# A change to a kernel

A Trainium2 kernel in raw Bass. Each change is traced through the code before it is run; then its result is given, and at the end why.

## The kernel

This version passes the check below. Parts that the changes do not touch are left out, as marked.

~~~python
import concourse.bass as bass
from concourse import mybir
from contextlib import ExitStack
F32 = mybir.dt.float32
ALU = mybir.AluOpType
ACT = mybir.ActivationFunctionType
AX = mybir.AxisListType
NB = 4
IMG, PATCH = 224, 4
GRID = IMG // PATCH
TOK = GRID * GRID + 1
D = 128
C = 128
STEPS = -(-TOK // C)
# ... lines 15 to 20 stand in the diff
SUB = 32
SUBS = D // SUB
EPS = 1e-5
# ... lines 24 to 31 left out
def need(engine, semaphore, value):
    if not isinstance(value, int) or value > 0:
        engine.wait_ge(semaphore, value)
def apart(engine):
    engine.nop(nofuse=True)
def vit_tower(nc, x, tok_WT, tok_b, tok_cls, projections, biases, taps_kvq, norm_w, WoT, bo, gfc1_wT, gfc1_b, gfc2_wT, gfc2_b, W1, b1, W2, b2, ln_g, ln_b,
              tv_W1, tv_b1, tv_W2, tv_b2, tv_ln_g, tv_ln_b, out):
    ctx = ExitStack()
    with ctx:
        def sb(name, shape, dt=F32):
            return ctx.enter_context(nc.sbuf_tensor(name, shape, dt))
# ... lines 43 to 54 left out
        We = sb("We", [D, D])
        SA = sb("SA", [D, 516])
        SB = sb("SB", [D, 512])
# ... lines 58 to 61 left out
        h1buf = sb("h1buf", [D, NB, STEPS, C])
        hn_dram = nc.dram_tensor("hn_kept", (NB, D, STEPS, C), F32).ap()
# ... lines 64 to 70 stand in the diff
            offset[0] += n
            t = work[:, at:at + n]
            if len(shape) == 2:
                return t.rearrange("p (a c) -> p a c", a=shape[0])
            if len(shape) == 3:
                return t.rearrange("p (a b c) -> p a b c", a=shape[0], b=shape[1])
# ... lines 77 to 83 stand in the diff
        kvg = [tile(NB * 3 * D, NB, 3 * D) for _ in range(3)]
        kT = [tile(NB * D, NB, D) for _ in range(2)]
        qT = [tile(NB * D, NB, D) for _ in range(2)]
        decay_g = tile(NB * C + 2 * NB)
        decay = decay_g[:, 0:NB * C].rearrange("p (b c) -> p b c", b=NB)
        glast = decay_g[0:1, NB * C:NB * C + 2 * NB]
        cdecay = tile(NB * C, NB, C)
        Bm = [tile(NB * C, NB, C) for _ in range(2)]
        Pm = [tile(NB * C, NB, C) for _ in range(2)]
        kd = [tile(NB * D, NB, D) for _ in range(2)]
# ... lines 94 to 101 left out
        X = [tile(NB * C, NB, C) for _ in range(2)]
# ... lines 103 to 121 left out
        logit = sb("logit", [D, 8])
        expo = sb("expo", [D, 8])
        expo1 = sb("expo1", [D, 8])
        ab = sb("ab", [D, 8])
        ab0 = sb("ab0", [D, NB])
        ssq = sb("ssq", [D, NB])
        ssk = sb("ssk", [D, NB])
        kn2 = sb("kn2", [D, NB])
        rk2 = sb("rk2", [D, NB])
        cneg = sb("cneg", [D, NB])
# ... lines 132 to 134 left out
        qn2e = [sb(f"qn2e{i}", [D, NB]) for i in range(2)]
# ... lines 136 to 145 left out
        bank = [ctx.enter_context(nc.psum_tensor(f"bank{i}", [D, 512], F32)) for i in range(8)]
        blk_ps, X_ps = bank[0][:, 0:256], bank[0][:, 256:512]
        def by4(t):
            return t[:, :].rearrange("p (b c) -> p b c", b=NB)
# ... lines 150 to 157 left out
        Wc = pro[:, 1664:1664 + D]
        wmean = pro[:, 1792:1793]
        wsum = pro[:, 1794:1795]
# ... lines 161 to 167 left out
        selA = pro[0:TAPS, 4800:4800 + D]
        selB = pro[0:TAPS, 4930:4930 + D]
# ... lines 170 to 173 left out
        xt_in = [sem("xt_in0"), sem("xt_in1")]
# ... lines 175 to 179 left out
        zeroed = sem("zeroed")
        con = sem("con")
        taps_ps = sem("taps_ps")
        taps_kept = sem("taps_kept")
        Wc_ready = sem("Wc_ready")
        WcT_ps = sem("WcT_ps")
        WcT_ready = sem("WcT_ready")
# ... lines 187 to 190 left out
        pro_dve = sem("pro_dve")
# ... lines 192 to 195 left out
        h0_ps = sem("h0_ps")
# ... lines 197 to 199 left out
        var1e_ready = sem("var1e_ready")
        rstd1_ready = sem("rstd1_ready")
        r_out = sem("r_out")
        r_row_ps = sem("r_row_ps")
        r_row_ready = sem("r_row_ready")
        rrows_set = sem("rrows_set")
        rrows_in = sem("rrows_in")
        hist_ready = sem("hist_ready")
        xs_ready = sem("xs_ready")
        xs_shifted = sem("xs_shifted")
        kvg_ps = sem("kvg_ps")
        kvg_ready = sem("kvg_ready")
        logit_ready = sem("logit_ready")
        expo_ready = sem("expo_ready")
        expo1_ready = sem("expo1_ready")
        ab_ready = sem("ab_ready")
# ... lines 216 to 221 left out
        decay_ready = sem("decay_ready")
        glast_ready = sem("glast_ready")
        ssk_ready = sem("ssk_ready")
        kn2_ready = sem("kn2_ready")
        rk2_ready = sem("rk2_ready")
        cneg_ready = sem("cneg_ready")
        knorm_ready = sem("knorm_ready")
# ... lines 229 to 231 left out
        cdecay_ready = sem("cdecay_ready")
        kd_ready = sem("kd_ready")
        kk_ps = sem("kk_ps")
        kq_ps = sem("kq_ps")
        B_ready = sem("B_ready")
        P_ready = sem("P_ready")
        qrows_ps = sem("qrows_ps")
        ssq_ready = sem("ssq_ready")
        qn2_ready = sem("qn2_ready")
# ... lines 241 to 264 left out
        dm_ps = sem("dm_ps")
        state_ready = sem("state_ready")
        so2_ready = sem("so2_ready")
        ovar_ready = sem("ovar_ready")
        oscale_ready = sem("oscale_ready")
        og_ready = sem("og_ready")
        ogT_ps = sem("ogT_ps")
        ogT_ready = sem("ogT_ready")
# ... lines 273 to 282 left out
        relu_ready = sem("relu_ready")
# ... lines 284 to 287 left out
        def on(j, lag):
            return not isinstance(j, int) or 0 <= j + lag < STEPS
        first, last = -2, STEPS + 1
# ... lines 291 to 294 left out
        LE, LF, LI, LC, LH = 2, 1, 0, -1, -2
        TV_FROM = 2
        block = ctx.enter_context(nc.Block())
        def row1(v):
            return v.rearrange("(a n) -> a n", a=1)
# ... lines 300 to 307 stand in the diff
        later_sp = [(nat[:, 0, :], WoT[:, :]), (nw_col, col1(norm_w))]
        later_act = [(nat[:, 1, :], gfc1_wT[:, :]), (gfc1_bc[:, :], col1(gfc1_b))]
        W_IN = 16 * (len(later_sp) + len(later_act))
        ffn = make_ffn(nc, ctx, sb, sem, work, locals())
        @block.sync
        def _(sp):
# ... lines 314 to 318 left out
            sp.dma_start(bo_rows[:, :], bo.partition_broadcast(D)).then_inc(bo_in, 16)
# ... lines 320 to 322 left out
            def body(j, par):
# ... lines 324 to 330 stand in the diff
                    s = j + LH
                    sp.wait_ge(hn_ready, s + 1)
                    sp.dma_start(hn_dram[:, :, bass.ds(s, 1), :].rearrange("b p s c -> p b (s c)"), hn).then_inc(hn_out, 16)
# ... lines 334 to 346 stand in the diff
                    sp.dma_start(hnT_dram[:, :, bass.ds(s, 1), :].rearrange("b p s c -> p b (s c)"), hnT).then_inc(hnT_out, 16)
                if on(j, LF):
                    s = j + LF
# ... lines 350 to 354 left out
                    sp.dma_start(g_raw[s % 2][:, 0:NB], g_dram[s, 0:NB * C].rearrange("(b t) -> t b", b=NB), allow_slow_non_contiguous=True).then_inc(g_in[s % 2], 16)
                    sp.dma_start(g_raw[s % 2][:, NB:3 * NB], g_dram[s, NB * C:NB * C + 2 * NB].partition_broadcast(D)).then_inc(g_in[s % 2], 16)
            iterations(body)
# ... lines 358 to 367 stand in the diff
            nc.scalar.activation(gate_sums[:, 0, :], ones[:, 0:NB], ACT.Silu)
            act.wait_ge(taps_ps, 1)
            for t, i in ((cwA, 0), (cwB, 4), (cbs, 2)):
                ins = nc.scalar.copy(t, bank[i][:, 0:384])
            ins.then_inc(taps_kept, 1)
            act.wait_ge(gate_ps, 1)
# ... lines 374 to 401 stand in the diff
                    act.wait_ge(gs_ready, s + 1)
                    need(act, o_ready, s)
# ... lines 404 to 413 stand in the diff
                    ins.then_inc(ssk_ready, 1)
                    act.wait_ge(q_ps, s + 1)
                    need(act, qm_ps, s - 1)
                    nc.scalar.activation(qT[p], by4(bank[4]), ACT.Silu).then_inc(qT_ready, 1)
                if on(j, LE):
                    s = j + LE
                    act.wait_ge(r_row_ps, s + 1)
# ... lines 421 to 427 stand in the diff
                    need(act, qn2_ready, s)
                    for b in range(NB):
                        ins = nc.scalar.activation(sq_q[:, b, :], by4(bank[1])[:, b, :], ACT.Square, accum_out=ssq[:, b:b + 1])
                    ins.then_inc(ssq_ready, 1)
                    act.wait_ge(kT_ps, s + 1)
                    nc.scalar.copy(kT[p], by4(bank[3])).then_inc(kT_ready, 1)
# ... lines 434 to 446 left out
                if on(j, LI):
                    s = j + LI
                    act.wait_ge(Y5ps_done, s + 1)
                    nc.scalar.copy(Y[32:64, :, 0:32], by32(bank[1])[32:64]).then_inc(Y5_ready, 1)
# ... lines 451 to 454 left out
                if on(j, LF):
                    s = j + LF
                    act.wait_ge(decay_ready, s + 1)
                    act.wait_ge(cneg_ready, s + 1)
                    need(act, P_ready, s)
                    need(act, kd_ready, s)
                    for b in range(NB):
                        ins = nc.scalar.activation(cdecay[:, b, :], decay[:, b, :], ACT.Copy, scale=cneg[:, b:b + 1])
                    ins.then_inc(cdecay_ready, 1)
                if on(j, LE):
                    s = j + LE
# ... lines 466 to 472 stand in the diff
                    nc.scalar.copy(X[par][0:64, :, 64:128], by64(X_ps)[0:64]).then_inc(X6_ready, 1)
                if on(j, LC):
# ... lines 475 to 477 left out
                    nc.scalar.copy(ogT, by4(bank[7])).then_inc(ogT_ready, 1)
                if on(j, LH):
                    s = j + LH
                    act.wait_ge(gf_ps, s + 1)
                    n = LAST if s == STEPS - 1 else C
                    for b in range(NB):
# ... lines 484 to 489 stand in the diff
        def _(pool):
# ... lines 491 to 496 left out
            nc.gpsimd.affine_select(out=ident[:, :], in_=ones[:, :], pattern=[[-1, D]], compare_op=ALU.is_equal,
                                    fill=0.0, base=0, channel_multiplier=1).then_inc(con, 1)
            pool.wait_ge(con, 1)
            nc.gpsimd.affine_select(out=not_first[:, :], in_=ones[:, 0:NB], pattern=[[0, NB]], compare_op=ALU.is_gt,
                                    fill=0.0, base=0, channel_multiplier=1)
# ... lines 502 to 508 stand in the diff
                nc.gpsimd.affine_select(out=t[:, 64:128], in_=ones[0:TAPS, 0:64], pattern=[[0, 64]],
                                        compare_op=ALU.is_equal, fill=0.0, base=-high, channel_multiplier=1)
# ... lines 511 to 517 stand in the diff
                for i, k in enumerate(MASKED):
# ... lines 519 to 521 left out
                    nc.gpsimd.affine_select(out=v, in_=v, pattern=[[-2 * m, n], [0, m]], compare_op=ALU.is_ge,
                                            fill=0.0, base=-m, channel_multiplier=1).then_inc(con, 1)
                pool.wait_ge(con, 2 + len(MASKED))
                for i, k in enumerate(MASKED):
# ... lines 526 to 528 left out
                    nc.gpsimd.affine_select(out=v, in_=v, pattern=[[2 * m, n], [0, m]], compare_op=ALU.is_ge,
                                            fill=0.0, base=2 * m - 1, channel_multiplier=-1).then_inc(con, 1)
            def body(j, par):
                p = 1 - par
                if on(j, LE):
# ... lines 534 to 545 stand in the diff
                    need(pool, rstd2_ready, s)
                    apart(pool)
                    nc.gpsimd.tensor_scalar(var2e[:, :], mv2[:, :, 1], EPS, None, ALU.add).then_inc(var2e_ready, 1)
# ... lines 549 to 551 left out
                if on(j, LE):
# ... lines 553 to 556 left out
                    nc.gpsimd.tensor_scalar(var1e[:, :], mv1[:, :, 1], EPS, None, ALU.add).then_inc(var1e_ready, 1)
# ... lines 558 to 590 left out
        def _(dve):
            nc.vector.memset(We[:, :], 0.0).then_inc(We_zero, 1)
# ... lines 593 to 596 left out
            nc.vector.memset(xs[0], 0.0)
            nc.vector.memset(xs[1], 0.0)
            for t in X:
                nc.vector.memset(t, 0.0)
            nc.vector.memset(Y, 0.0)
            nc.vector.memset(state, 0.0).then_inc(zeroed, 1)
# ... lines 603 to 617 stand in the diff
                kv, q = bank[5][:, 0:256], bank[5][:, 256:384]
                nc.vector.tensor_tensor(SA[:, 0:256], cwA[:, 0:256], kv, ALU.mult).then_inc(pro_dve, 1)
                nc.vector.tensor_tensor(SA[:, 386:514], cwA[:, 256:384], q, ALU.mult).then_inc(pro_dve, 1)
                dve.wait_ge(pro_dve, 3)
                nc.vector.tensor_tensor(SA[:, 0:256], cbs[:, 0:256], SA[:, 0:256], ALU.add)
                nc.vector.tensor_tensor(SB[:, 0:256], cwB[:, 0:256], kv, ALU.mult)
                dve.wait_ge(pro_dve, 4)
                nc.vector.tensor_tensor(SA[:, 386:514], cbs[:, 256:384], SA[:, 386:514], ALU.add)
                nc.vector.tensor_tensor(SB[:, 384:512], cwB[:, 256:384], q, ALU.mult).then_inc(folded, 1)
            def output_weights():
                dve.wait_ge(con, 2)
                nc.vector.tensor_reduce(ident32[:, :], ident[:, :].rearrange("p (r c) -> p c r", r=SUBS), AX.X, ALU.add).then_inc(pro_dve, 1)
# ... lines 630 to 632 left out
                dve.wait_ge(pro_dve, 5)
# ... lines 634 to 644 left out
            def body(j, par):
# ... lines 646 to 686 left out
                if on(j, LI):
# ... lines 688 to 690 left out
                    nc.vector.tensor_tensor(gs[par][:, :], g_raw[par][:, 0:NB], g_raw[par][:, 2 * NB:3 * NB], ALU.mult).then_inc(gs_ready, 1)
                grow(1)
                if on(j, LH):
# ... lines 694 to 703 left out
                    apart(dve)
                    for b in range(NB):
                        ins = nc.vector.bn_aggr(mv2[:, b, :], stats2[:, b, :])
                    ins.then_inc(mv2_ready, 1)
# ... lines 708 to 714 stand in the diff
                if j == first:
                    center_weights()
                if on(j, LE):
                    s = j + LE
                    def keep_h0():
# ... lines 720 to 722 left out
                        nc.vector.tensor_tensor(h, by4(bank[1]), bo_rows[:, :].unsqueeze(1).broadcast_to([D, NB, D]), ALU.add).then_inc(h0_kept, 1)
                    dve.wait_ge(h0_ps, s + 1)
# ... lines 725 to 753 left out
                if on(j, LF):
                    s = j + LF
                    dve.wait_ge(expo_ready, s + 1)
                    need(dve, ab_ready, s)
                    nc.vector.tensor_scalar(expo1[:, :], expo[:, :], 1.0, None, ALU.add).then_inc(expo1_ready, 1)
                    dve.wait_ge(expo1_ready, s + 1)
                    need(dve, glast_ready, s)
                    nc.vector.reciprocal(ab[:, :], expo1[:, :]).then_inc(ab_ready, 1)
# ... lines 762 to 774 stand in the diff
                    dve.wait_ge(vsum_ready, s + 1)
                    need(dve, vt_ready, s)
                    nc.vector.tensor_scalar(vmean[:, :], vsum[:, :], 1.0 / D, None, ALU.mult).then_inc(vmean_ready, 1)
                    dve.wait_ge(knorm_ready, s + 1)
# ... lines 779 to 785 left out
                if on(j, LC):
                    s = j + LC
                    dve.wait_ge(pz_ps, s + 1)
                    dve.wait_ge(QMs_ready, s + 1)
# ... lines 790 to 795 stand in the diff
                    dve.wait_ge(alpha_ps, s + 1)
                    need(dve, g_out, 16 * s)
                    need(dve, cdecay_ready, s)
                    nc.vector.tensor_tensor_scan(decay.rearrange("p b c -> p (b c)"), bank[2][:, :],
                                                 ident4[:, :, :].rearrange("p b c -> p (b c)"), 0.0, ALU.mult, ALU.add).then_inc(decay_ready, 1)
                    dve.wait_ge(decay_ready, s + 1)
                    nc.vector.tensor_copy(glast[:, NB:2 * NB], ab[0:1, 0:NB])
                    nc.vector.tensor_tensor(glast[:, 0:NB], decay[0:1, :, C - 1], ab[0:1, 0:NB], ALU.mult).then_inc(glast_ready, 1)
                if on(j, LC):
                    s = j + LC
# ... lines 806 to 823 stand in the diff
                    s = j + LE
                    dve.wait_ge(rrows_in, 32 * (s + 1))
# ... lines 826 to 832 stand in the diff
                    dve.wait_ge(dm_ps, s + 1)
                    for b in range(NB):
# ... lines 835 to 850 stand in the diff
                                                             ALU.mult, ALU.mult).then_inc(og_ready, 1)
                if on(j, LF):
                    s = j + LF
                    dve.wait_ge(kk_ps, s + 1)
                    dve.wait_ge(cdecay_ready, s + 1)
                    need(dve, blk_ps_done, 6 * (s - 1))
                    nc.vector.tensor_tensor(Bm[p], by4(bank[4]), cdecay, ALU.mult).then_inc(B_ready, 1)
                    dve.wait_ge(B_ready, s + 1)
# ... lines 859 to 864 left out
                    nc.vector.tensor_tensor(Xd[p][:, :, 1:SUB:2], Xd[p][:, :, 1:SUB:2], pairs, ALU.add).then_inc(X_ready, 1)
                    dve.wait_ge(X_ready, 5 * s + 1)
                    nc.vector.transpose(Yd[p].rearrange("p b c -> p (b c)"), Xd[p].rearrange("p b c -> p (b c)")).then_inc(Y_ready, 1)
                if on(j, LF):
                    s = j + LF
# ... lines 870 to 875 stand in the diff
        def _(pe):
# ... lines 877 to 881 left out
            pe.wait_ge(con, 2)
# ... lines 883 to 887 left out
            def fold_weights():
                pe.wait_ge(zeroed, 1)
                pe.wait_ge(Wc_ready, 1)
                tr(bank[3][:, 0:D], Wc, ident[:, :]).then_inc(WcT_ps, 1)
                pe.wait_ge(WcT_ready, 1)
                pe.wait_ge(proj_in, 16 * len(projection))
                for to, at, n in ((0, 0, 256), (256, 384, 128)):
                    mm(bank[5][:, to:to + n], WcT, rhs_all[:, at:at + n], start=True, stop=False)
                    ins = mm(bank[5][:, to:to + n], onehot2, bias_row[:, at:at + n], start=False, stop=True)
                ins.then_inc(fold_ps, 1)
                for to, at, n in ((0, 256, 128), (128, 512, 2)):
                    mm(bank[6][:, to:to + n], WcT, rhs_all[:, at:at + n], start=True, stop=False)
                    ins = mm(bank[6][:, to:to + n], onehot2, bias_row[:, at:at + n], start=False, stop=True)
                ins.then_inc(gate_ps, 1)
            def body(j, par):
                p = 1 - par
                F_, I_, C_, H_, E_ = on(j, LF), on(j, LI), on(j, LC), on(j, LH), on(j, LE)
                s1, s0, c, h, e = j + LF, j + LI, j + LC, j + LH, j + LE
                def level_blocks(k):
                    if not I_:
                        return
                    if k <= 5:
                        pe.wait_ge(Y_ready, 5 * s0 + k)
                    else:
                        pe.wait_ge(Yd_kept, s0 + 1)
                        pe.wait_ge(Y5_ready, s0 + 1)
                        if E_:
                            pe.wait_ge(r_row_ready, e + 1)
                        if C_:
                            need(pe, ogT_ready, c)
                    need(pe, blk_ready, 6 * s0 + k - 1)
                    if k == 1:
                        need(pe, X6_ready, s0)
                    apart(pe)
                    for b in range(NB):
                        if k < 5:
                            for r in range(SUBS):
                                ins = mm(by32(blk_ps)[sub(r), b], Bm[par][sub(r), b, sub(r)], Yd[par][sub(r), b, :], start=True, stop=True)
                        elif k == 5:
                            for r in (0, 64):
                                ins = mm(by32(blk_ps)[r + 32:r + 64, b], Bm[par][r:r + 32, b, r + 32:r + 64],
                                         Yd[par][r:r + 32, b, :], start=True, stop=True)
                        else:
                            ins = mm(by64(bank[7])[64:128, b], Bm[par][0:64, b, 64:128], Y[0:64, b, :], start=True, stop=True)
                    ins.then_inc(blk_ps_done, 1)
                def level_update(k):
                    if not I_:
                        return
                    pe.wait_ge(blk_ready, 6 * s0 + k)
                    if k == 6:
                        pe.wait_ge(X5_ready, s0 + 1)
                        pe.wait_ge(Xd_kept, s0 + 1)
                    apart(pe)
                    if k == 5:
                        if F_:
                            pe.wait_ge(ssq_ready, s1 + 1)
                            apart(pe)
                        for b in range(NB):
                            ins = mm(by32(bank[1])[32:64, b], Xd[par][32:64, b, :], N5[32:64, b, :], start=True, stop=True)
                        ins.then_inc(Y5ps_done, 1)
                    for b in range(NB):
                        if k < 5:
                            for r in range(SUBS):
                                ins = mm(by32(X_ps)[sub(r), b], newblk[k][sub(r), b, :], Xd[par][sub(r), b, :], start=True, stop=True)
                        elif k == 5:
                            for r in (0, 64):
                                ins = mm(by32(X_ps)[r:r + 32, b], N5[r + 32:r + 64, b, :],
                                         Xd[par][r + 32:r + 64, b, :], start=True, stop=True)
# ... lines 956 to 965 stand in the diff
                        ins = mm(by4(bank[5])[:, b, :], kT[p][:, b, :], state[:, b, :], start=True, stop=True)
                    ins.then_inc(km_ps, 1)
                if H_:
                    pe.wait_ge(ogT_ready, h + 1)
                    need(pe, hnT_ready, h)
                    need(pe, o_ready, h + 1)
                    for b in range(NB):
# ... lines 973 to 1020 stand in the diff
                    pe.wait_ge(rstd1_ready, e + 1)
                    need(pe, ogT_ready, c)
                    tr(bank[7][0:NB, 0:C], rstd1[:, :], ident[:, :]).then_inc(r_row_ps, 1)
                level_blocks(4)
                if C_:
# ... lines 1026 to 1030 left out
                level_update(4)
                if F_:
                    pe.wait_ge(qT_ready, s1 + 1)
                    if E_:
                        pe.wait_ge(h0_kept, e + 1)
                    for b in range(NB):
# ... lines 1037 to 1047 stand in the diff
                level_blocks(5)
                if F_:
                    pe.wait_ge(ab0_ready, s1 + 1)
                    need(pe, decay_ready, s1)
                    for b in range(NB):
                        ins = tr(by4(bank[2])[:, b, :], ab0[:, b:b + 1].broadcast_to([D, D]), ident[:, :])
# ... lines 1054 to 1093 left out
def make_ffn(nc, ctx, sb, sem, work, A):
    bank, h1buf, ones = A["bank"], A["h1buf"], A["ones"]
    by4 = A["by4"]
# ... lines 1097 to 1100 left out
    at = [0]
    HALF = GROUP // 2
    def tile(*shape):
        n = 1
        for k in shape:
            n *= k
        t = work[:, at[0]:at[0] + n]
        at[0] += n
        if len(shape) == 2:
            t = t.rearrange("p (a c) -> p a c", a=shape[0])
        if len(shape) == 3:
            t = t.rearrange("p (a b c) -> p a b c", a=shape[0], b=shape[1])
        return t
# ... lines 1114 to 1188 left out
    def row1(v):
        return v.rearrange("(a n) -> a n", a=1)
# ... lines 1191 to 1222 left out
    def sync(sp):
        def fetch(u):
            par = u % 2
            need(sp, hid_ps, FB * (u - 1))
            sp.dma_start(ghT[par][:, :, :], kept(hnT_dram, u)).then_inc(ghT_in[par], 16)
# ... lines 1228 to 1234 stand in the diff
        def store(u):
            par = u % 2
            if u < LASTU:
                sp.wait_ge(y_ready, u + 1)
                b, g = u // GROUPS, u % GROUPS
                dst = out[b, g * (GROUP * C):(g + 1) * (GROUP * C), :].rearrange("(t p) d -> p t d", p=C)
# ... lines 1241 to 1333 left out
        par = LASTU % 2
# ... lines 1335 to 1435 left out
        par = LASTU % 2
# ... lines 1437 to 1444 left out
        mm = nc.tensor.matmul
# ... lines 1446 to 1552 left out
~~~

## The check

Each version is built for the chip and then run in the instruction-level simulator with its race detector on. The run must end, and the outputs must be finite and agree with the reference within bounds. A version can fail by a data race, a semaphore race, a deadlock, NaN or inf, wrong values, a read of memory that it has not written, or a refusal by the build. The simulator fills memory that was never written with NaN and refuses most reads of bytes that still belong to an earlier tile. The race detector takes semaphore waits and drains, with what follows from them, as order. Queue order serves between TensorE's matmuls and transposes, except in the row-tile case below; on another engine it does not order a compute instruction's write after an earlier compute instruction's read, whatever the distance. It also counts as data races, when nothing orders them, two engines on one PSUM bank and 32-partition quadrant, reads included; two matmuls from different row tiles of one tiling mode into one bank and quadrant; and two Pool instructions in which different Q7 cores both read or both write the same 16 partitions, the cores being counted from each operand's start partition. A wait on an engine's compute instruction covers its earlier compute instructions. Most reads of SBUF or PSUM bytes last written under another tensor's name are refused, padding included.

## Change 1, to the kernel above

~~~diff
--- before.py
+++ after.py
@@ -15,6 +15,9 @@
 LAST = TOK - C * (STEPS - 1)
 PIX = 3 * PATCH * PATCH
 KX = PIX + 3
+HALF_ROWS = 64
+UP = slice(HALF_ROWS, HALF_ROWS + KX)
+KV_PARTS = 3
 TAPS = 4
 HIST = TAPS - 1
 MASKED = (1, 2, 3, 4)
@@ -64,7 +67,7 @@
         hnT_dram = nc.dram_tensor("hnT_kept", (NB, D, STEPS, C), F32).ap()
         r_dram = nc.dram_tensor("r_kept", (STEPS, NB, C), F32).ap()
         g_dram = nc.dram_tensor("g_kept", (STEPS, NB * C + 2 * NB), F32).ap()
-        work = sb("work", [D, 25736])
+        work = sb("work", [D, 25744])
         offset = [0]
         def tile(n, *shape):
             at = offset[0]
@@ -77,7 +80,8 @@
             return t
         xt = [tile(NB * C, NB, C) for _ in range(2)]
         XW = HIST + C
-        xs = [tile(NB * XW, NB, XW) for _ in range(2)]
+        XS = XW + 1
+        xs = [tile(NB * XS, NB, XS) for _ in range(2)]
         streams_end = offset[0]
         rrows = tile(NB * C, NB, C)
         prologue_start = offset[0]
@@ -300,8 +304,8 @@
         def col1(v):
             return v.rearrange("(p a) -> p a", a=1)
         embedding = [
-            (We[0:PIX, :], tok_WT[:, :]), (We[PIX:PIX + 1, :], row1(tok_b)),
-            (We[PIX + 2:PIX + 3, :], tok_cls.rearrange("a b p -> (a b) p")),
+            (We[64:64 + PIX, :], tok_WT[:, :]), (We[64 + PIX:64 + PIX + 1, :], row1(tok_b)),
+            (We[64 + PIX + 2:64 + KX, :], tok_cls.rearrange("a b p -> (a b) p")),
         ]
         conv_taps = [(cwT, taps_kvq[:, :]), (cb_row[:, 0:384], row1(biases[514:898]))]
         projection = [(rhs_all[:, 0:514], projections[:, :]), (bias_row[:, 0:514], row1(biases[0:514]))]
@@ -324,7 +328,7 @@
                 s = j + LE + 1
                 if 2 <= s < STEPS:
                     sp.wait_ge(xs_ready, s - 1)
-                    sp.dma_start(xt[s % 2][0:KX], x[:, :, s * C:(s + 1) * C]).then_inc(xt_in[s % 2], 16)
+                    sp.dma_start(xt[s % 2][UP], x[:, :, s * C:(s + 1) * C]).then_inc(xt_in[s % 2], 16)
                 if 0 <= j - TV_FROM < NE:
                     ffn["load_tv"](sp, j - TV_FROM)
                 if on(j, LH):
@@ -334,13 +338,13 @@
                 if on(j, LE):
                     s = j + LE
                     sp.wait_ge(r_row_ready, s + 1)
-                    sp.dma_start(r_dram[s], rrows[64:64 + NB, 0, :]).then_inc(r_out, 16)
+                    sp.dma_start(r_dram[s], rrows[0:NB, 0, :]).then_inc(r_out, 16)
                     sp.wait_ge(r_out, 16 * (s + 1))
                     if s == 0:
                         sp.wait_ge(rrows_set, 1)
                     need(sp, xs_ready, s)
-                    sp.dma_start(rrows[0:PIX + 1], r_dram[s].partition_broadcast(PIX + 1)).then_inc(rrows_in, 16)
-                    sp.dma_start(rrows[PIX + 2:KX], r_dram[s:s + 1]).then_inc(rrows_in, 16)
+                    sp.dma_start(rrows[64:64 + PIX + 1], r_dram[s].partition_broadcast(PIX + 1)).then_inc(rrows_in, 16)
+                    sp.dma_start(rrows[64 + PIX + 2:64 + KX], r_dram[s:s + 1]).then_inc(rrows_in, 16)
                 if on(j, LH):
                     s = j + LH
                     sp.wait_ge(hnT_ready, s + 1)
@@ -358,10 +362,10 @@
             ffn["sync"](sp)
         @block.scalar
         def _(act):
-            act.dma_start(xt[0][0:KX], x[:, :, 0:C]).then_inc(xt_in[0], 16)
+            act.dma_start(xt[0][UP], x[:, :, 0:C]).then_inc(xt_in[0], 16)
             for dst, src in projection:
                 act.dma_start(dst, src).then_inc(proj_in, 16)
-            act.dma_start(xt[1][0:KX], x[:, :, C:2 * C]).then_inc(xt_in[1], 16)
+            act.dma_start(xt[1][UP], x[:, :, C:2 * C]).then_inc(xt_in[1], 16)
             for dst, src in later_act:
                 act.dma_start(dst, src).then_inc(w_in, 16)
             act.wait_ge(ones_set, 1)
@@ -374,28 +378,35 @@
             nc.scalar.copy(SA[0:64, 256:386], bank[6][0:64, 0:130]).then_inc(gate_kept, 1)
             def body(j, par):
                 p = 1 - par
-                def kvg_out(b):
+                def gates_out():
                     if on(j, LF):
                         s = j + LF
-                        act.wait_ge(kvg_ps, NB * s + b + 1)
-                        if b == 0:
-                            need(act, og_ready, NB * (s - 2))
+                        act.wait_ge(kvg_ps, KV_PARTS * s + 1)
+                        need(act, og_ready, NB * (s - 2))
+                        need(act, expo_ready, s)
+                        in_bank2 = bank[2][:, 0:3 * 130].rearrange("p (b c) -> p b c", b=3)
+                        nc.scalar.mul(logit[:, :].rearrange("p (a b) -> p b a", a=2)[:, 0:3, :], in_bank2[:, :, 128:130], -1.0)
+                        nc.scalar.mul(logit[:, 3:8:4], bank[7][:, 256:258], -1.0).then_inc(logit_ready, 1)
+                        nc.scalar.activation(kvg[s % 3][:, 0:3, 256:384], in_bank2[:, :, 0:128], ACT.Silu)
+                        nc.scalar.activation(kvg[s % 3][:, 3, 256:384], bank[7][:, 128:256], ACT.Silu).then_inc(kvg_ready, 1)
+                def kv_out(i):
+                    if on(j, LF):
+                        s = j + LF
+                        act.wait_ge(kvg_ps, KV_PARTS * s + i + 2)
+                        if i == 0:
                             need(act, kd_ready, s - 2)
                             need(act, vt_ready, s - 2)
-                            need(act, expo_ready, s)
-                        ins = nc.scalar.mul(logit[:, b:b + 5:4], bank[4 - b % 2][:, 384:386], -1.0)
-                        if b == NB - 1:
-                            ins.then_inc(logit_ready, 1)
-                        nc.scalar.activation(kvg[s % 3][:, b, :], bank[4 - b % 2][:, 0:384], ACT.Silu).then_inc(kvg_ready, 1)
-                kvg_out(0)
-                kvg_out(1)
+                        nc.scalar.activation(kvg[s % 3][:, 2 * i:2 * i + 2, 0:256], bank[4 - i][:, :].rearrange("p (b c) -> p b c", b=2),
+                                             ACT.Silu).then_inc(kvg_ready, 1)
+                gates_out()
+                kv_out(0)
+                kv_out(1)
                 if on(j, LC):
                     s = j + LC
                     act.wait_ge(z_ps, s + 1)
                     need(act, dm_ps, s)
                     nc.scalar.copy(Zn, by4(bank[5])).then_inc(Zn_ready, 1)
                     nc.scalar.copy(Xd[p], ident32[:, :].unsqueeze(1).broadcast_to([D, NB, SUB])).then_inc(X_reset, 1)
-                kvg_out(2)
                 if on(j, LC):
                     s = j + LC
                     act.wait_ge(qm_ps, s + 1)
@@ -404,10 +415,9 @@
                     for b in range(NB):
                         ins = nc.scalar.activation(QMs[:, b, :], by4(bank[6])[:, b, :], ACT.Copy, scale=gs[p][:, b:b + 1])
                     ins.then_inc(QMs_ready, 1)
-                kvg_out(3)
                 if on(j, LF):
                     s = j + LF
-                    act.wait_ge(kvg_ready, NB * (s + 1))
+                    act.wait_ge(kvg_ready, KV_PARTS * (s + 1))
                     need(act, kn2_ready, s)
                     for b in range(NB):
                         ins = nc.scalar.activation(sq[:, b, :], kvg[s % 3][:, b, 0:D], ACT.Square, accum_out=ssk[:, b:b + 1])
@@ -421,7 +431,7 @@
                     need(act, r_out, 16 * s)
                     if s == 0:
                         act.wait_ge(rrows_set, 1)
-                    nc.scalar.copy(rrows[64:64 + NB, 0, :], bank[7][0:NB, 0:C]).then_inc(r_row_ready, 1)
+                    nc.scalar.copy(rrows[0:NB, 0, :], bank[7][0:NB, 0:C]).then_inc(r_row_ready, 1)
                 if on(j, LF):
                     s = j + LF
                     act.wait_ge(qrows_ps, s + 1)
@@ -466,7 +476,7 @@
                     act.wait_ge(hist_ready, s + 1)
                     act.wait_ge(xs_ready, s + 1)
                     need(act, q_ps, s - 1)
-                    nc.scalar.copy(xs[par][64:64 + KX, :, 1:XW], xs[par][0:KX, :, 0:XW - 1]).then_inc(xs_shifted, 1)
+                    nc.scalar.copy(xs[par][0:KX, :, 1:XS], xs[par][UP, :, 0:XW]).then_inc(xs_shifted, 1)
                 if on(j, LI):
                     s = j + LI
                     act.wait_ge(Xps_done, 6 * s + 6)
@@ -484,6 +494,14 @@
                         ins = nc.scalar.activation(relu_h[:, b, 0:n], by4(bank[1])[:, b, 0:n], ACT.Relu, bias=gfc1_bc[:, 0:1],
                                                    accum_out=gate_sums[:, s, b:b + 1])
                     ins.then_inc(relu_ready, 1)
+                if on(j, LF):
+                    s = j + LF
+                    act.wait_ge(kvg_ready, KV_PARTS * (s + 1))
+                    act.wait_ge(cdecay_ready, s + 1)
+                    need(act, dm_ps, s - 1)
+                    for b in range(NB):
+                        ins = nc.scalar.activation(kd[p][:, b, :], kvg[s % 3][:, b, 0:D], ACT.Copy, scale=cdecay[:, b, C - 1:C])
+                    ins.then_inc(kd_ready, 1)
             iterations(body)
             ffn["scalar"](act)
         @block.gpsimd
@@ -502,7 +520,7 @@
             for b in range(NB):
                 nc.gpsimd.tensor_copy(ident4[:, b, :], ident[:, :])
             nc.gpsimd.memset(rrows, 1.0).then_inc(rrows_set, 1)
-            sel = ((selA, 3, 2), (selB, 1, 0))
+            sel = ((selA, 2, 3), (selB, 0, 1))
             for t, low, high in sel:
                 nc.gpsimd.affine_select(out=t[:, 0:64], in_=ones[0:TAPS, 0:64], pattern=[[0, 64]],
                                         compare_op=ALU.is_equal, fill=0.0, base=-low, channel_multiplier=1)
@@ -511,7 +529,7 @@
             nc.gpsimd.affine_select(out=onehot2.rearrange("p (h c) -> p h c", h=2), in_=ones[0:1, :].rearrange("p (h c) -> p h c", h=2),
                                     pattern=[[0, 2], [1, 64]], compare_op=ALU.is_equal, fill=0.0, base=-(PIX + 1), channel_multiplier=0)
             nc.gpsimd.affine_select(out=onehot1, in_=ones[0:1, :], pattern=[[1, D]],
-                                    compare_op=ALU.is_equal, fill=0.0, base=-(PIX + 1), channel_multiplier=0).then_inc(con, 1)
+                                    compare_op=ALU.is_equal, fill=0.0, base=-(64 + PIX + 1), channel_multiplier=0).then_inc(con, 1)
             pool.wait_ge(con, 2)
             pool.wait_ge(zeroed, 1)
             def level_masks():
@@ -534,12 +552,12 @@
                     s = j + LE
                     if s > 0:
                         pool.wait_ge(xs_ready, s)
+                        pool.wait_ge(xs_shifted, s)
                         need(pool, q_ps, s - 1)
-                        need(pool, xs_shifted, s - 1)
                         apart(pool)
-                        nc.gpsimd.tensor_copy(xs[par][0:KX, :, 0:HIST], xs[p][0:KX, :, C:XW]).then_inc(hist_ready, 1)
+                        nc.gpsimd.tensor_copy(xs[par][:, :, 0:HIST], xs[p][:, :, C:XW]).then_inc(hist_ready, 1)
                     else:
-                        nc.gpsimd.memset(xs[par][0:KX, :, 0:HIST], 0.0).then_inc(hist_ready, 1)
+                        nc.gpsimd.memset(xs[par][:, :, 0:HIST], 0.0).then_inc(hist_ready, 1)
                 if on(j, LH):
                     s = j + LH
                     pool.wait_ge(mv2_ready, s + 1)
@@ -603,15 +621,15 @@
             def center_weights():
                 dve.wait_ge(we_in, 16 * len(embedding))
                 dve.wait_ge(zeroed, 1)
-                nc.vector.tensor_reduce(wsum[0:KX, :], We[0:KX, :], AX.X, ALU.add).then_inc(pro_dve, 1)
+                nc.vector.tensor_reduce(wsum[UP, :], We[UP, :], AX.X, ALU.add).then_inc(pro_dve, 1)
                 dve.wait_ge(pro_dve, 1)
-                nc.vector.tensor_scalar(wmean[0:KX, :], wsum[0:KX, :], 1.0 / D, None, ALU.mult).then_inc(pro_dve, 1)
+                nc.vector.tensor_scalar(wmean[UP, :], wsum[UP, :], 1.0 / D, None, ALU.mult).then_inc(pro_dve, 1)
                 dve.wait_ge(pro_dve, 2)
-                nc.vector.tensor_scalar(Wc[0:KX, :], We[0:KX, :], wmean[0:KX, :], None, ALU.subtract).then_inc(Wc_ready, 1)
+                nc.vector.tensor_scalar(Wc[UP, :], We[UP, :], wmean[UP, :], None, ALU.subtract).then_inc(Wc_ready, 1)
             def fold_weights():
                 dve.wait_ge(WcT_ps, 1)
                 nc.vector.tensor_copy(WcT.rearrange("p (h c) -> p h c", h=2)[:, :, 0:KX],
-                                      bank[3][:, 0:KX].unsqueeze(1).broadcast_to([D, 2, KX])).then_inc(WcT_ready, 1)
+                                      bank[3][:, UP].unsqueeze(1).broadcast_to([D, 2, KX])).then_inc(WcT_ready, 1)
             def fold_taps():
                 dve.wait_ge(fold_ps, 1)
                 dve.wait_ge(taps_kept, 1)
@@ -708,7 +726,7 @@
                 new_blocks(2)
                 if on(j, LI):
                     s = j + LI
-                    dve.wait_ge(kvg_ready, NB * (s + 1))
+                    dve.wait_ge(kvg_ready, KV_PARTS * (s + 1))
                     need(dve, vmean_ready, s)
                     nc.vector.tensor_reduce(vsum[:, :], kvg[s % 3][:, :, D:2 * D], AX.X, ALU.add).then_inc(vsum_ready, 1)
                 grow(2)
@@ -762,13 +780,6 @@
                     dve.wait_ge(ab_ready, s + 1)
                     need(dve, alpha_ps, s)
                     nc.vector.tensor_tensor(ab0[:, :], ab[:, 0:NB], not_first[:, :], ALU.mult).then_inc(ab0_ready, 1)
-                if on(j, LI):
-                    s = j + LI
-                    dve.wait_ge(cdecay_ready, s + 1)
-                    need(dve, dm_ps, s - 1)
-                    for b in range(NB):
-                        ins = nc.vector.tensor_scalar(kd[par][:, b, :], kvg[s % 3][:, b, 0:D], cdecay[:, b, C - 1:C], None, ALU.mult)
-                    ins.then_inc(kd_ready, 1)
                 new_blocks(4)
                 if on(j, LI):
                     s = j + LI
@@ -790,6 +801,19 @@
                     need(dve, og_ready, NB * s)
                     need(dve, so2_ready, s)
                     nc.vector.tensor_tensor(o, by4(bank[6]), QMs, ALU.add).then_inc(o_ready, 1)
+                if on(j, LF):
+                    s = j + LF
+                    dve.wait_ge(kvg_ready, KV_PARTS * (s + 1))
+                    dve.wait_ge(ssk_ready, s + 1)
+                    dve.wait_ge(ab_ready, s + 1)
+                    need(dve, rk2_ready, s)
+                    need(dve, knorm_ready, s)
+                    nc.vector.tensor_scalar(kn2[:, :], ssk[:, :], 1e-24, None, ALU.max).then_inc(kn2_ready, 1)
+                    dve.wait_ge(kn2_ready, s + 1)
+                    nc.vector.reciprocal(rk2[:, :], kn2[:, :]).then_inc(rk2_ready, 1)
+                    dve.wait_ge(rk2_ready, s + 1)
+                    need(dve, cdecay_ready, s)
+                    nc.vector.scalar_tensor_tensor(cneg[:, :], rk2[:, :], -1.0, ab[:, 4:8], ALU.mult, ALU.mult).then_inc(cneg_ready, 1)
                 new_blocks(5)
                 if on(j, LF):
                     s = j + LF
@@ -806,18 +830,6 @@
                     dve.wait_ge(so2_ready, s + 1)
                     need(dve, oscale_ready, s)
                     nc.vector.scalar_tensor_tensor(ovar[:, :], so2[:, :], 1.0 / D, qn2e[p][:, :], ALU.mult, ALU.add).then_inc(ovar_ready, 1)
-                if on(j, LF):
-                    s = j + LF
-                    dve.wait_ge(kvg_ready, NB * (s + 1))
-                    dve.wait_ge(ssk_ready, s + 1)
-                    need(dve, rk2_ready, s)
-                    need(dve, knorm_ready, s)
-                    nc.vector.tensor_scalar(kn2[:, :], ssk[:, :], 1e-24, None, ALU.max).then_inc(kn2_ready, 1)
-                    dve.wait_ge(kn2_ready, s + 1)
-                    nc.vector.reciprocal(rk2[:, :], kn2[:, :]).then_inc(rk2_ready, 1)
-                    dve.wait_ge(rk2_ready, s + 1)
-                    need(dve, cdecay_ready, s)
-                    nc.vector.scalar_tensor_tensor(cneg[:, :], rk2[:, :], -1.0, ab[:, 4:8], ALU.mult, ALU.mult).then_inc(cneg_ready, 1)
                 if j == first:
                     sub_masks()
                 if on(j, LE):
@@ -826,7 +838,7 @@
                     dve.wait_ge(xt_in[par], 16 * (s // 2 + 1))
                     need(dve, q_ps, s - 1)
                     need(dve, hist_ready, s)
-                    nc.vector.tensor_tensor(xs[par][0:KX, :, HIST:XW], rrows[0:KX], xt[par][0:KX, :, :],
+                    nc.vector.tensor_tensor(xs[par][UP, :, HIST:XW], rrows[UP], xt[par][UP, :, :],
                                             ALU.mult).then_inc(xs_ready, 1)
                 if on(j, LC):
                     s = j + LC
@@ -835,16 +847,11 @@
                         ins = nc.vector.scalar_tensor_tensor(state[:, b, :], state[:, b, :], g_raw[p][:, NB + b:NB + b + 1], by4(bank[5])[:, b, :],
                                                              ALU.mult, ALU.add)
                     ins.then_inc(state_ready, 1)
-                if on(j, LF):
-                    s = j + LF
-                    dve.wait_ge(ssq_ready, s + 1)
-                    need(dve, ovar_ready, s - 1)
-                    nc.vector.tensor_scalar(qn2e[p][:, :], ssq[:, :], 1e-24, EPS, ALU.max, ALU.mult).then_inc(qn2_ready, 1)
                 new_blocks(6)
                 if on(j, LC):
                     s = j + LC
                     dve.wait_ge(oscale_ready, s + 1)
-                    dve.wait_ge(kvg_ready, NB * (s + 1))
+                    dve.wait_ge(kvg_ready, KV_PARTS * (s + 1))
                     need(dve, ogT_ps, s)
                     for b in range(NB):
                         nc.vector.scalar_tensor_tensor(og[:, b, :], o[:, b, :], oscale[:, b:b + 1], kvg[s % 3][:, b, 2 * D:3 * D],
@@ -870,6 +877,9 @@
                     dve.wait_ge(kq_ps, s + 1)
                     need(dve, pz_ps, s - 1)
                     nc.vector.tensor_tensor(Pm[p], by4(bank[3]), cdecay, ALU.mult).then_inc(P_ready, 1)
+                    dve.wait_ge(ssq_ready, s + 1)
+                    need(dve, ovar_ready, s - 1)
+                    nc.vector.tensor_scalar(qn2e[p][:, :], ssq[:, :], 1e-24, EPS, ALU.max, ALU.mult).then_inc(qn2_ready, 1)
             iterations(body)
             ffn["vector"](dve)
         @block.tensor
@@ -956,10 +966,42 @@
                         else:
                             ins = mm(by64(X_ps)[0:64, b], N6[64:128, b, :], X[par][64:128, b, 64:128], start=True, stop=True)
                     ins.then_inc(Xps_done, 1)
-                def kvg_rows(b):
-                    t = bank[4 - b % 2]
-                    mm(t[:, 0:386], xs[p][:, b, HIST:XW], SA[:, 0:386], start=True, stop=False)
-                    mm(t[:, 0:256], xs[p][:, b, 1:1 + C], SB[:, 0:256], start=False, stop=True).then_inc(kvg_ps, 1)
+                def kv_rows(b):
+                    if not F_:
+                        return
+                    if b == 0:
+                        pe.wait_ge(xs_ready, s1 + 1)
+                        pe.wait_ge(xs_shifted, s1 + 1)
+                        need(pe, B_ready, s1)
+                    if b == 2:
+                        need(pe, P_ready, s1)
+                    t = bank[4 - b // 2][:, 256 * (b % 2):256 * (b % 2) + 256]
+                    mm(t, xs[p][:, b, HIST:XW], SA[:, 0:256], start=True, stop=False)
+                    ins = mm(t, xs[p][:, b, 1:1 + C], SB[:, 0:256], start=False, stop=True)
+                    if b % 2 == 1:
+                        ins.then_inc(kvg_ps, 1)
+                def gates_and_h0():
+                    if F_:
+                        pe.wait_ge(xs_shifted, s1 + 1)
+                        need(pe, decay_ready, s1)
+                        if C_:
+                            need(pe, ogT_ready, c)
+                    if E_:
+                        pe.wait_ge(xt_in[par], 16 * (e // 2 + 1))
+                        need(pe, relu_ready, h)
+                        if C_:
+                            need(pe, ssq_ready, c + 1)
+                    apart(pe)
+                    for b in range(NB):
+                        if F_:
+                            t = bank[2][:, 130 * b:130 * b + 130] if b < 3 else bank[7][:, 128:258]
+                            gate = mm(t, xs[p][0:KX, b, HIST + 1:XS], SA[0:KX, 256:386], start=True, stop=True)
+                            if b == NB - 1:
+                                gate.then_inc(kvg_ps, 1)
+                        if E_:
+                            ins = mm(by4(bank[1])[:, b, :], xt[par][UP, b, :], We[UP, :], start=True, stop=True)
+                            if b == NB - 1:
+                                ins.then_inc(h0_ps, 1)
                 if C_:
                     need(pe, state_ready, c)
                     for b in range(NB):
@@ -973,48 +1015,31 @@
                         ins = mm(by4(bank[6])[:, b, :], ogT[:, b, :], Wo_T[:, :], start=True, stop=True)
                     ins.then_inc(wo_ps, 1)
                 level_blocks(1)
-                if F_:
-                    pe.wait_ge(xs_ready, s1 + 1)
-                    pe.wait_ge(xs_shifted, s1 + 1)
-                    need(pe, B_ready, s1)
-                    kvg_rows(0)
+                gates_and_h0()
+                if j == first:
+                    fold_weights()
                 level_update(1)
-                if F_:
-                    need(pe, P_ready, s1)
-                    kvg_rows(1)
+                kv_rows(0)
+                kv_rows(1)
+                level_blocks(2)
+                kv_rows(2)
+                level_update(2)
+                kv_rows(3)
                 if C_:
                     pe.wait_ge(Rn_ready, c + 1)
                     pe.wait_ge(X6_ready, c + 1)
                     for b in range(NB):
                         ins = mm(by4(bank[5])[:, b, :], X[p][:, b, :], Rn[:, b, :], start=True, stop=True)
                     ins.then_inc(z_ps, 1)
-                level_blocks(2)
-                if E_:
-                    pe.wait_ge(xt_in[par], 16 * (e // 2 + 1))
-                    need(pe, relu_ready, h)
-                    if C_:
-                        need(pe, ssq_ready, c + 1)
-                    for b in range(NB):
-                        ins = mm(by4(bank[1])[:, b, :], xt[par][0:KX, b, :], We[0:KX, :], start=True, stop=True)
-                    ins.then_inc(h0_ps, 1)
-                if j == first:
-                    fold_weights()
-                level_update(2)
-                if F_:
-                    pe.wait_ge(kvg_ready, NB * s1 + 1)
-                    kvg_rows(2)
+                level_blocks(3)
                 if C_:
                     need(pe, h1_ready, c)
                     for b in range(NB):
                         ins = mm(by4(bank[6])[:, b, :], qT[p][:, b, :], state[:, b, :], start=True, stop=True)
                     ins.then_inc(qm_ps, 1)
-                level_blocks(3)
-                if F_:
-                    pe.wait_ge(kvg_ready, NB * s1 + 2)
-                    kvg_rows(3)
                 level_update(3)
                 if F_:
-                    pe.wait_ge(kvg_ready, NB * s1 + 3)
+                    pe.wait_ge(kvg_ready, KV_PARTS * s1 + 2)
                     mm(bank[4][:, :], SA[:, 386:514], xs[p][:, :, HIST:XW], start=True, stop=False)
                     mm(bank[4][:, :], SB[:, 384:512], xs[p][:, :, 1:1 + C], start=False, stop=True).then_inc(q_ps, 1)
                 if E_:
@@ -1037,11 +1062,12 @@
                         ins = tr(by4(bank[1])[:, b, :], qT[p][:, b, :], ident[:, :])
                     ins.then_inc(qrows_ps, 1)
                 if C_:
+                    pe.wait_ge(kd_ready, c + 1)
                     for b in range(NB):
                         ins = mm(by4(bank[5])[:, b, :], kd[p][:, b, :], Zn[:, b, :], start=True, stop=True)
                     ins.then_inc(dm_ps, 1)
                 if F_:
-                    pe.wait_ge(kvg_ready, NB * s1 + 4)
+                    pe.wait_ge(kvg_ready, KV_PARTS * s1 + 3)
                     for b in range(NB):
                         ins = tr(by4(bank[3])[:, b, :], kvg[s1 % 3][:, b, 0:D], ident[:, :])
                     ins.then_inc(kT_ps, 1)
@@ -1228,7 +1254,7 @@
             need(sp, fhnb_ready, u - 1)
             sp.dma_start(fhn[par][:, :, :], kept(hn_dram, u)).then_inc(fhn_in[par], 16)
         sp.wait_ge(A["q_ps"], STEPS)
-        sp.wait_ge(A["kvg_ps"], NB * STEPS)
+        sp.wait_ge(A["kvg_ps"], KV_PARTS * STEPS)
         sp.wait_ge(A["hist_ready"], STEPS)
         sp.wait_ge(A["hn_out"], 16 * STEPS)
         sp.wait_ge(A["hnT_out"], 16 * STEPS)
~~~

### Trace

1. Hunks in order.
- Constants: HALF_ROWS=64, UP=64:115 (KX=48+3=51), KV_PARTS=3.
- `work` grows to 25744; `xs` rows go from XW=131 to XS=132.
- `We`, `xt`, `wsum`, `wmean`, `Wc` and the rrows broadcast move to rows 64:115; r staging moves to `rrows[0:NB]`.
- ACT: `kvg_out(b)` becomes `gates_out` and `kv_out(0/1)`; the shift now goes from UP to rows 0:51; `kd` moves here from DVE.
- Pool: tap selectors swapped, onehot1 at 64+49, history copied over all partitions.
- DVE: the cneg chain moves earlier, qn2 moves after P, kd is removed.
- PE: gates go to bank 2 and bank 7[128:258], interleaved with h0 in bank 1; k and v go to banks 4 and 3; z_ps and qm_ps move later; a kd_ready wait is added.
- The end wait on kvg_ps becomes 3*STEPS.

2. Space. Two xs tiles grow by NB each, 8 elements in all, which is 25744-25736. The growth is 32 bytes per partition. FFN tiles start at 0 in `work`; their sizes are not printed.

3. Tap arithmetic. Upper index 3+t holds token t. The shift `xs[0:KX, :, 1:XS] <- xs[UP, :, 0:XW]` has 131 columns on each side, so lower index c equals upper c-1. Slice HIST:XW gives upper t, lower t-1; slice 1:1+C gives upper t-2, lower t-3. The selectors are A low 2, high 3, and B low 0, high 1, which matches. Gates read lower 4:132, which is upper 3:131, token t, against `SA[0:64,256:386]`. The conv bias must sit on the current token: row 64+49=113, and onehot1 names that. All agree.

4. Constant rows. rrows takes 64:113 (49 rows) and 114:115; row 113 stays 1.0 from the memset behind `rrows_set`. We takes 64:112, 112:113 and 114:115; row 113 is zero. `Wc` rows outside UP are transposed as well; the clearing line would be in 593-596, left out. `bank[3][:, UP]` selects the moved columns after the transpose.

5. xs races. At E step s the pool waits xs_ready s and xs_shifted s, so both halves of slot p (s-1) are written before it reads them. It writes slot par, last read by PE for s-2, under `need(q_ps, s-1)`; gates and kv of that step precede q on PE. Can the shift collide with the pool's write to lower 0:3? `act.wait_ge(hist_ready, s + 1)` stands before it. The shift does not write lower column 0, and no matmul reads it. At s=0 the memset follows `zeroed`. DVE writes columns 3:131 only.

6. r staging. ACT writes `rrows[0:4,0,:]` after `need(r_out,16*s)`, and the DMA reads the same rows. The broadcast targets rows 64 and up after xs_ready s.

7. Bank 2. Gates use 3*130=390 columns. The previous reader is the decay scan; `need(pe, decay_ready, s1)` covers it. The next writer is the alpha transpose; before it PE waits kvg_ready 3*s1+2 and 3*s1+3, past the gates increment.

8. Bank 7. Earlier users are the r_row copy, level 6 blocks and ogT. j=-1: xs_shifted 1 follows r_row_ready 1 through the DMA and xs_ready. j=1: ogT need is 0, level 6 of step 0 was read by DVE; `need(blk_ready, 6*s0+k-1)` = 6 in level_blocks(1) covers it. A middle trip j=10: ogT_ready 9 covers ogT of step 8. The next writer, the r_row transpose, comes after the kvg_ready 3*s1+2 wait, so ACT's gate reads are over.

9. Bank 1, the delicate one. qn2 with its ssq_ready wait used to stand before Y_ready on DVE, so Y_ready 1 implied that ACT had finished reading qrows. That link is gone. At j=0 h0 (e=2) writes bank 1, C_ is false, so the ssq need is skipped, and level_update(5) did not run at j=-1. Is ACT's Square read of step 0 ordered before it? gates_and_h0 waits `xs_shifted, s1 + 1` = 2. ACT issues that shift at j=-1 after the Square block, and a wait on an engine's compute instruction covers its earlier compute instructions. At later j, level_update(5) of the previous iteration also waited ssq_ready. The Y5 copy is covered by level_blocks(6), and gf by relu_ready h.

10. Row tiles. Gates are at rows 0:51 and h0 at 64:115, in different banks: 2 or 7 against 1. Both operands of each start on the same row, 0 or 64, which are legal tile rows. Level 6 in bank 7 uses rows 0:64, the same row tile as the gates.

11. Banks 4 and 3. Each b takes 256 columns. The `start=True` of b=1 clears the bank's written bits, but b=0's pair has finished and no later matmul adds to it. The Trainium skill (PSUM page) says only bits are cleared, not data. kv_rows(0) needs B_ready, kv_rows(2) needs P_ready. kvg_ps counts gates 1, bank 4 2, bank 3 3; ACT waits 3s+1, 3s+2, 3s+3. q rewrites bank 4 after kvg_ready 3s1+2; kT rewrites bank 3 after 3s1+3.

12. Logit layout. The view "(a b) -> b a" with a=2 puts (b,a) at 4a+b for b<3; `3:8:4` gives 3 and 7. This equals the former b:b+5:4. In and out shapes are [D,3,2].

13. kd on ACT. Step s=j+1 has parity p; PE reads kd[p] for c=j-1, with `wait_ge(kd_ready, c + 1)`. The rewrite of slot p waits dm_ps s-1=j, this iteration's dm, which needs kd_ready j, set two iterations earlier. No cycle. cdecay's rewrite still needs kd_ready s. In kv_out, `need(kd_ready, s-2)` also orders ACT's own Square and PE's kT read of step s-3, since that kd follows both in ACT's order. The DVE waits removed with kd were cdecay_ready, already taken before B, and an older dm_ps that the state update's wait covers.

14. Moved DVE chains. cneg(s) now reads ab before glast(s), so `need(glast_ready, s)` before the next reciprocal covers that read; ab_ready is waited. knorm_ready s is already waited in the LI block. Can waiting ssk_ready before new_blocks(5) hang? ACT reaches ssk after z_ps and qm_ps, both issued by PE before level_update(3), and the DVE work for those is earlier. No cycle. qn2 waits ovar_ready s-1, produced earlier in the same iteration; ovar reads two iterations later, past many waits on DVE's own semaphores.

15. Weights. Gates at j=-1 read SA rows written by gate_kept on ACT, covered by xs_shifted 1. The place of fold_taps on DVE is left out; the PE waits before kv_rows(0) (xs_ready, xs_shifted, B_ready) are as before.

16. Weighing. No printed fault remains. The riskiest access is h0 into bank 1 at j=0 after the lost ssq_ready link, closed by `pe.wait_ge(xs_shifted, s1 + 1)`. The forecast is a pass, with residual doubt in the left-out lines.

Verdict before the run: it passes the check (chance of passing: 82 in 100).

### Result

The version passed the check. It also gave the right result on a Trainium2 chip.

## Why change 1 passed

A near version failed with a data race:

~~~text
RaceCondition: Serialization hazard (Pool instruction with Q7 core 0 writing SBUF partitions 64-79 then Pool instruction with Q7 core 4 writing SBUF partitions 64-79): the earlier instruction is Pool instruction #24 and engine Pool is only synchronized with Pool instructions through #23 when the current instruction issues; two Q7 cores both reading, or both writing, the same 16 SBUF partitions at the same time can corrupt data and hang the Pool engine (seen on trn2 hardware). Make the Pool engine wait for the earlier instruction's completion before it issues the current one.
Earlier instruction:
[cut]
~~~

From that version to this one:

~~~diff
--- before.py
+++ after.py
@@ -553,10 +553,10 @@
                     if s > 0:
                         pool.wait_ge(xs_ready, s)
+                        pool.wait_ge(xs_shifted, s)
                         need(pool, q_ps, s - 1)
-                        need(pool, xs_shifted, s - 1)
                         apart(pool)
-                        nc.gpsimd.tensor_copy(xs[par][UP, :, 0:HIST], xs[p][UP, :, C:XW]).then_inc(hist_ready, 1)
+                        nc.gpsimd.tensor_copy(xs[par][:, :, 0:HIST], xs[p][:, :, C:XW]).then_inc(hist_ready, 1)
                     else:
-                        nc.gpsimd.memset(xs[par][UP, :, 0:HIST], 0.0).then_inc(hist_ready, 1)
+                        nc.gpsimd.memset(xs[par][:, :, 0:HIST], 0.0).then_inc(hist_ready, 1)
                 if on(j, LH):
                     s = j + LH
~~~

The place most likely to break was Pool's history write in `xs`. The stream's live rows now start at partition 64, but the other Pool operands whose slices are printed start at partition 0. The check's text counts Q7 cores from each operand's start partition.

The near version wrote `xs[par][UP, :, 0:HIST]`, so core 0 served partitions 64-79. In a 128-row operand starting at 0, core 4 serves them. The message names exactly this: core 0, then core 4, both writing 64-79, with Pool synchronized with itself only through #23. #24 is likely the first `memset` on `UP`, and the later one likely the `var1e` write or a mask; the message as printed names neither. Neither queue order nor `apart` supplies a completion wait.

This version uses `xs[par][:, :, 0:HIST]` and `xs[p][:, :, C:XW]`, both from partition 0, so core 4 keeps 64-79 in both.

The wider copy also reads the lower columns that ACT's shift writes. `pool.wait_ge(xs_shifted, s)` orders that read; the old `need(pool, xs_shifted, s - 1)` would not cover slot `p`. The wider copy with the old wait was not run. ACT's next shift waits `hist_ready`, and rows outside the streams are zeroed before `zeroed`.

The trace in hindsight. The forecast was right, but the real risk was missed. Step 5 ordered the history copy against ACT, PE and DVE, and correctly used `xs_shifted` s, yet it never counted Q7 cores, although the check states that rule. Step 16 named h0 in bank 1 as the riskiest access; its closing wait recounts correctly (s1 + 1 = 2 at j=0).

Step 3 misquotes an operand: "against `SA[0:64,256:386]`" should be `SA[0:KX, 256:386]`, 51 rows; the 64-row form is ACT's `gate_kept` copy. The tap conclusion stands.

Step 4 (zeros outside `UP` in `Wc`), step 15 (place of `fold_taps`) and, for FFN sizes, step 2 rest on left-out lines. The passing run settles them for the simulator; the correct chip result supports them there.

To carry over. When a change moves a Pool operand to another start partition, recount which Q7 core serves each 16 partitions in it and in neighbouring Pool instructions, and look for a completion wait where they differ. When the operand is widened to keep the map, check the waits for the extra rows it reads and writes.
